# A change to a kernel

A Trainium2 kernel in Tile for eight cores. Each change is traced through the code before it is run; then its result is given, and at the end why.

## The reference

~~~python
import numpy as np
import jax
import jax.numpy as jnp
def _softmax(x, axis=-1):
    return jax.nn.softmax(x, axis=axis)
def _gelu(x):
    return jax.nn.gelu(x, approximate=True)
def _silu(x):
    return jax.nn.silu(x)
def _sigmoid(x):
    return jax.nn.sigmoid(x)
def _layernorm(x, axis=-1, eps=1e-05):
    m = jnp.mean(x, axis=axis, keepdims=True)
    v = jnp.var(x, axis=axis, keepdims=True)
    return (x - m) / jnp.sqrt(v + eps)
def _scatter_add(tgt, idx, src, axis=0):
    return tgt.at[idx].add(src)
def _segment_sum(src, seg, n):
    return jax.ops.segment_sum(src, seg, n)
kernel_name = 'mk_adj_resnorm_d1_adj_r2_4fba0b'
def setup_float32(seed: int=0):
    np.random.seed(seed)
    _w = jnp.asarray
    def _rec_inputs():
        import jax
        import jax.numpy as jnp
        _gk = jax.random.key(0)
        x = -0.001547 + 1.001 * jax.random.normal(jax.random.fold_in(_gk, 1), (2048, 64), jnp.float32)
        _w = (1.0 + jnp.arange(2048, dtype=jnp.float32)) ** (-0.5)
        _w = _w / _w.mean()
        _pij = jnp.clip(0.000976562 * _w[:, None] * _w[None, :], 0.0, 1.0)
        _a = jax.random.uniform(jax.random.fold_in(_gk, 2), (2048, 2048)) < _pij
        _a = jnp.logical_or(_a, jnp.eye(2048, dtype=bool))
        _af = _a.astype(jnp.float32)
        _af = _af * jax.random.uniform(jax.random.fold_in(_gk, 3), (2048, 2048), jnp.float32, 0.05, 1)
        adj = _af
        return (x, adj)
    x, adj = _rec_inputs()
    def _L0_gnn_setup():
        import jax, jax.numpy as jnp
        import numpy as np
        def _laplacian(A):
            d = jnp.sum(A, axis=-1)
            dinv = 1.0 / jnp.sqrt(d)
            return A * dinv[:, None] * dinv[None, :]
        def _poly(A, theta):
            t = jax.nn.sigmoid(theta)
            N = A.shape[-1]
            P = jnp.eye(N, dtype=A.dtype)
            seg = P
            for i in range(theta.shape[0]):
                seg = seg @ A
                P = P + seg * t[i]
            return P
        key = jax.random.key(0)
        k1, k2, k3, k4 = jax.random.split(key, 4)
        N, DIN, DOUT, K_CHEB = (2048, 64, 64, 2)
        return {'x': jax.random.normal(k1, (N, DIN), dtype=jnp.float32), 'A': jax.random.uniform(k2, (N, N), dtype=jnp.float32), 'theta': jax.random.normal(k3, (K_CHEB,), dtype=jnp.float32), 'W': jax.random.normal(k4, (DOUT, DIN), dtype=jnp.float32) / np.float32(np.sqrt(DIN)), 'b': jnp.zeros((DOUT,), dtype=jnp.float32), 'k': 4}
    _L0_gnn_all = _L0_gnn_setup()
    _L0_gnn_in = {k: v for k, v in _L0_gnn_all.items() if k in ('theta', 'W', 'b')}
    del _L0_gnn_all
    return {'x': x, 'adj': adj, 'L0_gnn_theta': _L0_gnn_in['theta'], 'L0_gnn_W': _L0_gnn_in['W'], 'L0_gnn_b': _L0_gnn_in['b']}
def reference_float32(x, adj, L0_gnn_theta, L0_gnn_W, L0_gnn_b):
    import jax
    import jax.numpy as jnp
    def _L0_gnn_ref(x, A, theta, W, b, k):
        import jax, jax.numpy as jnp
        import numpy as np
        def _laplacian(A):
            d = jnp.sum(A, axis=-1)
            dinv = 1.0 / jnp.sqrt(d)
            return A * dinv[:, None] * dinv[None, :]
        def _poly(A, theta):
            t = jax.nn.sigmoid(theta)
            N = A.shape[-1]
            P = jnp.eye(N, dtype=A.dtype)
            seg = P
            for i in range(theta.shape[0]):
                seg = seg @ A
                P = P + seg * t[i]
            return P
        S = _laplacian(A)
        S = _poly(S, theta)
        S = _laplacian(S)
        rank = jnp.argsort(jnp.argsort(-S, axis=-1), axis=-1)
        mask = jnp.where(rank < k, jnp.float32(1.0), jnp.float32(0.0))
        S = S * mask
        x = S @ x
        return x @ W.T + b
    x = _layernorm(x + _L0_gnn_ref(x, adj, L0_gnn_theta, L0_gnn_W, L0_gnn_b, 4), axis=-1)
    return x
_drawn_inputs = setup_float32
def setup_float32(seed=0):
    import zlib
    import numpy as np
    out = dict(_drawn_inputs(seed))
    spreads = {'L0_gnn_b': (0.0, 0.1)}
    factors = {'L0_gnn_theta': 64.0}
    for name, (base, spread) in spreads.items():
        noise = np.random.default_rng([zlib.crc32(name.encode()), seed]).standard_normal(out[name].shape)
        drawn = base * np.exp(spread * noise) if base else spread * noise
        out[name] = jnp.asarray(drawn.astype(out[name].dtype))
    for name, factor in factors.items():
        out[name] = (out[name] * factor).astype(out[name].dtype)
    return out
def setup_inputs():
    return {k: jnp.asarray(v).astype(jnp.bfloat16) for k, v in setup_float32(0).items()}
def reference(**inputs):
    out = reference_float32(**{k: v.astype(jnp.float32) for k, v in inputs.items()})
    return jax.tree.map(lambda v: v.astype(jnp.bfloat16), out)
~~~

## The kernel

This version passes the check below.

~~~python
import concourse.bass as bass
from concourse import mybir
from concourse.masks import make_identity
F32 = mybir.dt.float32
BF = mybir.dt.bfloat16
U32 = mybir.dt.uint32
I32 = mybir.dt.int32
ALU = mybir.AluOpType
ACTF = mybir.ActivationFunctionType
N, P, KT, D = 2048, 128, 16, 64
def input_shard_spec():
    return {"adj": (("core_a", "core_b", "hbm"), None)}
def kernel(tc, ins, outs):
    nc = tc.nc
    x, adj = ins["x"], ins["adj"]
    theta, W, b = ins["L0_gnn_theta"], ins["L0_gnn_W"], ins["L0_gnn_b"]
    out = outs[0]
    groups = [list(range(8))]
    with (
        tc.sbuf_pool(name="sb", bufs=1) as sb,
        tc.psum_pool(name="ps", bufs=1) as ps,
        tc.tile_pool(name="dr", bufs=1, space=bass.MemoryType.DRAM) as dr,
        tc.manual_schedule(engines={mybir.EngineType.PE, mybir.EngineType.DVE, mybir.EngineType.Activation, mybir.EngineType.SP, mybir.EngineType.Pool}),
    ):
        aown = sb.tile([P, 2, N], BF, name="aown")
        A0 = [[sb.tile([P, 8, 258], BF, name=f"A0_{t}{h}") for h in range(2)] for t in range(2)]
        A = [[sb.tile([P, 8, 512], BF, name=f"A{n}_{t}") for t in range(2)] for n in range(1, 4)]
        th = sb.tile([P, 2], BF, name="th")
        nc.scalar.dma_start(out=th[:], in_=theta[:].unsqueeze(0).broadcast_to([P, 2]))
        nc.scalar.preload_act_table(ACTF.Sigmoid)
        OWN = [(0, 512), (512, 512), (1024, 512), (1536, 256), (1792, 256)]
        for c0, w in OWN:
            nc.sync.dma_start(out=aown[:, :, c0 : c0 + w], in_=adj[:, c0 : c0 + w].rearrange("(t p) c -> p t c", p=P))
        wz = sb.tile([P, 512], BF, name="wz")
        nc.vector.memset(wz[:], 0.0)
        wbd = sb.tile([P, 2, D], BF, name="wbd")
        xa = sb.tile([P, KT, D], BF, name="xa")
        brow = sb.tile([P, D], BF, name="brow")
        xown = sb.tile([P, 2, D], BF, name="xown")
        nc.vector.memset(wbd[:], 0.0)
        for h in range(2):
            nc.sync.dma_start(out=wbd[h * D : (h + 1) * D, h, :], in_=W[:, :])
        nc.sync.dma_start(
            out=xa[:, 0:12, :].rearrange("p (g k) d -> p g k d", k=4), in_=x[0:1536, :].rearrange("(g p k) d -> p g k d", p=P, k=4)
        )
        nc.sync.dma_start(out=xa[:, 12:16, :], in_=x[1536:N, :].rearrange("(k p) d -> p k d", p=P))
        own = nc.vector.partition_id() * 256
        def keep_warm(n, i):
            warm = ps.tile([P, 512], F32, name=f"warm{i}", tag="acc", bufs=5)
            for _ in range(n):
                nc.tensor.matmul(warm[:], wz[:, :P], wz[:], start=True, stop=True)
        keep_warm(5, 0)
        ident = sb.tile([P, P], BF, name="ident")
        make_identity(nc, ident[:])
        cmat = sb.tile([P, P], BF, name="cmat")
        nc.vector.memset(cmat[:], 0.0)
        for h in range(2):
            nc.vector.memset(cmat[h * D : (h + 1) * D, h * D : (h + 1) * D], -1.0 / D)
        nc.vector.tensor_add(cmat[:], cmat[:], ident[:])
        ones = sb.tile([P, 1], BF, name="ones")
        nc.vector.memset(ones[:], 1.0)
        t01 = sb.tile([P, 2], F32, name="t01")
        nc.scalar.activation(t01[:], th[:], ACTF.Sigmoid)
        nc.scalar.preload_act_table(ACTF.Abs_reciprocal_sqrt)
        onec = sb.tile([P, 1], F32, name="onec")
        nc.vector.memset(onec[:], 1.0)
        epsc = sb.tile([P, 1], F32, name="epsc")
        nc.vector.memset(epsc[:], 1e-5)
        rdall = sb.tile([P, 8, 2], F32, name="rdall")
        gall = sb.tile([P, 8, 2], F32, name="gall")
        crow = sb.tile([P, 8, 256], F32, name="crow")
        oall = [sb.tile([P, 8 * D], BF, name=f"oall{t}") for t in range(2)]
        with (
            tc.collective(
                replica_groups=groups,
                shared_outs=[rdall[:], gall[:], crow[:], oall[0][:], oall[1][:]]
                + [A0[t][h][:] for t in range(2) for h in range(2)]
                + [A[n][t][:] for n in range(3) for t in range(2)],
                sems=17,
            ) as cc,
        ):
            nsem = iter(range(5, 17))
            def share(n, t, c0, w):
                dst = A[n - 1][t][:, :, c0 : c0 + w] if n else A0[t][c0 // 256][:, :, :w]
                sem = cc.sems[next(nsem)]
                src = aown[:, t, n * 512 + c0 : n * 512 + c0 + w]
                cc.remote_dma_broadcast_einops(dst, src, remote_sem=sem, repeat="R p c -> S p R c")
                cc.wait_inc(sem, 16, acquire=[dst])
            rev = sb.tile([P, N], I32, name="rev")
            nc.gpsimd.iota(rev[:], pattern=[[-1, N]], base=N - 1, channel_multiplier=0)
            AT = [sb.tile([P, 4, 256], BF, name=f"AT{q}") for q in range(4)]
            at = lambda k, t: AT[k // 4][:, k % 4, t * P : (t + 1) * P]
            pd = ps.tile([P, 2], F32, name="pd", tag="sp")
            def dmm(k0, k1):
                for t in range(2):
                    for k in range(k0, k1):
                        nc.tensor.matmul(
                            pd[:, t : t + 1], at(k, t), ones[:], start=(k == 0 and t == 0), stop=False, skip_group_check=True
                        )
            pts = {}
            def transposes(pi):
                c0, w = OWN[pi]
                for t in range(2):
                    pt = pts[pi, t] = ps.tile([P, 4, P], BF, name=f"pt{pi}{t}", tag="acc", bufs=5)
                    for k in range(w // P):
                        nc.tensor.transpose(pt[:, k, :], aown[:, t, c0 + k * P : c0 + (k + 1) * P], ident[:])
            def evac(copy, pi, t):
                c0, w = OWN[pi]
                k0 = c0 // P
                copy(AT[k0 // 4][:, k0 % 4 : k0 % 4 + w // P, t * P : (t + 1) * P], pts[pi, t][:, : w // P, :])
            ra = sb.tile([P, 2], F32, name="ra")
            vcopy, acopy = nc.vector.tensor_copy, nc.scalar.copy
            transposes(0)
            evac(vcopy, 0, 0)
            evac(vcopy, 0, 1)
            transposes(1)
            evac(vcopy, 1, 0)
            hold = sb.tile([P, 1], BF, name="hold")
            nc.gpsimd.tensor_copy(hold[:], at(4, 0)[:, 0:1])
            share(0, 0, 0, 256)
            evac(acopy, 1, 1)
            transposes(2)
            nc.vector.tensor_reduce(ra[:], aown[:, :, 1536:1792], axis=mybir.AxisListType.X, op=ALU.add)
            evac(acopy, 2, 0)
            evac(vcopy, 2, 1)
            dmm(0, 4)
            transposes(4)
            evac(acopy, 4, 0)
            evac(vcopy, 4, 1)
            dmm(4, 8)
            dmm(8, 12)
            rah = sb.tile([P, 2, 2], BF, name="rah")
            nc.gpsimd.tensor_copy(rah[:, 0, :], ra[:])
            nc.gpsimd.tensor_tensor(rah[:, 1, :], ra[:], rah[:, 0, :], op=ALU.subtract)
            for h in range(2):
                nc.tensor.matmul(pd[:], ident[:], rah[:, h, :], start=False, stop=False, skip_group_check=True)
            dmm(14, 16)
            wT = sb.tile([P, P], BF, name="wT")
            xT = [sb.tile([P, 4, P], BF, name=f"xT{h}") for h in range(2)]
            pwT = ps.tile([P, P], F32, name="pwT", tag="acc", bufs=5)
            nc.tensor.matmul(pwT[:], wbd[:].rearrange("p h d -> p (h d)"), cmat[:], start=True, stop=True)
            px = [ps.tile([P, 4, P], BF, name=f"pxT{h}", tag="tr", bufs=2) for h in range(2)]
            def xt(h):
                for kk in range(4):
                    k = h * 8 + kk * 2
                    nc.tensor.transpose(px[h][:, kk, :], xa[:, k : k + 2, :].rearrange("p k d -> p (k d)"), ident[:])
            xt(0)
            transposes(3)
            xt(1)
            rdo = sb.tile([P, 2], F32, name="rdo")
            nc.vector.reciprocal(rdo[:], pd[:])
            nc.vector.tensor_copy(wT[:], pwT[:])
            down = sb.tile([P, 2], F32, name="down")
            nc.vector.tensor_copy(down[:], pd[:])
            acopy(xT[0][:], px[0][:])
            evac(vcopy, 3, 1)
            evac(vcopy, 3, 0)
            cc.remote_dma_broadcast_einops(rdall[:], rdo[:], remote_sem=cc.sems[0], repeat="R p c -> S p R c")
            cc.wait_inc(cc.sems[0], 16, acquire=[rdall[:]])
            rd = rdall[:].rearrange("p r t -> p (r t)")
            share(0, 1, 0, 256)
            share(0, 0, 256, 256)
            share(0, 1, 256, 256)
            fac = sb.tile([P, 512], F32, name="fac")
            nc.gpsimd.tensor_scalar(
                fac[:], rev[:, 1536:], 2.0**-22, 1.0 - 2.0**-12 - 511 * 2.0**-22, op0=ALU.mult, op1=ALU.add
            )
            dinvo = sb.tile([P, 2], F32, name="dinvo")
            nc.scalar.activation(dinvo[:], down[:], ACTF.Abs_reciprocal_sqrt)
            zd = dr.tile([1536, D], BF, name="zd")
            zs = sb.tile([P, 12, D], BF, name="zs")
            zb = sb.tile([P, 4, D], BF, name="zb")
            def z_part(h):
                pz = ps.tile([P, 8, D], F32, name=f"pz{h}", tag="tr", bufs=2)
                for kk in range(4):
                    nc.tensor.matmul(pz[:, kk * 2 : kk * 2 + 2, :], xT[h][:, kk, :], wT[:], start=True, stop=True)
                return pz
            pz = [z_part(0)]
            sd = sb.tile([P, 8, 2], F32, name="sd")
            ATs = [sb.tile([P, 256], BF, name=f"ATs{k}") for k in range(KT)]
            def scale(*ks):
                for k in ks:
                    for cs in (slice(0, P), slice(P, 256)) if k == 0 else (slice(0, 256),):
                        nc.vector.tensor_scalar(ATs[k][:, cs], AT[k // 4][:, k % 4, cs], rd[:, k : k + 1], None, op0=ALU.mult)
            def vec_hi(dst, src):
                nc.vector.tensor_copy(dst[:, :, 0], src)
            def vec_lo(dst, src):
                nc.vector.tensor_sub(dst[:, :, 1], src, dst[:, :, 0])
            nc.scalar.activation(sd[:], rdall[:], ACTF.Abs_reciprocal_sqrt)
            vu = [A0[t][0][:, :, 256:258] for t in range(2)]
            scale(0, 2, 4)
            vec_hi(vu[0], sd[:, :, 0])
            vec_lo(vu[0], sd[:, :, 0])
            scale(6)
            vec_hi(vu[1], sd[:, :, 1])
            scale(8)
            vec_lo(vu[1], sd[:, :, 1])
            scale(10, 12, 14, 1, 3, 5, 7, 9, 11, 13, 15)
            rdt = sb.tile([P, KT], F32, name="rdt")
            nc.vector.tensor_scalar(rdt[:], rd, t01[:, 1:2], None, op0=ALU.mult)
            ATt = [sb.tile([P, P], BF, name=f"ATt{k}") for k in range(KT)]
            T = [sb.tile([P, N], F32, name=f"T{t}") for t in range(2)]
            def T_act(t):
                nc.scalar.activation(T[t][:], aown[:, t, :], ACTF.Copy, scale=t01[:, 0:1])
            def T_diag(t):
                blk = T[t][:, bass.ds(own + t * P, P)]
                nc.vector.scalar_tensor_tensor(blk, ident[:], down[:, t : t + 1], blk, op0=ALU.mult, op1=ALU.add)
            pieces = [(t, n * 512, 512) for n in range(3) for t in range(2)] + [(0, 1536, 256), (0, 1792, 256), (1, 1536, 256), (1, 1792, 192), (1, 1984, 64)]
            cva = [sb.tile([P, 24], F32, name=f"cva{t}") for t in range(2)]
            tails = [sb.tile([P, 512 + 24 * t], F32, name=f"tail{t}") for t in range(2)]
            cvb = [sb.tile([P, 24], F32, name="cvb0")[:], tails[1][:, 512:]]
            slots = [cva[t][:, n * 8 : n * 8 + 8] for n in range(3) for t in range(2)]
            slots += [cvb[t][:, 8 * j : 8 * j + 8] for t, j in ((0, 1), (0, 2), (1, 1), (1, 2))]
            accs = {}
            Thl = sb.tile([P, 2, 256], BF, name="Thl")
            KO = list(range(0, KT, 2)) + list(range(1, KT, 2))
            def mm0(*ks, h, ride):
                for k in ks:
                    for t in range(2):
                        if (t, h) not in accs:
                            accs[t, h] = ps.tile([P, 512], F32, name=f"acc{t}{h}", tag="acc", bufs=5)
                        w = 258 if ride else 256
                        nc.tensor.matmul(
                            accs[t, h][:, :w],
                            ATs[k][:, t * P : (t + 1) * P],
                            A0[k % 2][h][:, k // 2, :w],
                            start=(k == 0),
                            stop=(k == KT - 1),
                            skip_group_check=True,
                        )
            def vec_mm(*ks, h, vec):
                for t in range(2):
                    for k in ks:
                        nc.tensor.matmul(
                            accs[t, h][:, 256:258], ATs[k][:, t * P : (t + 1) * P], vec[:, k // 2, :], start=False, stop=False, skip_group_check=True
                        )
            def hsum(h, nm):
                r = sb.tile([P, 2], F32, name=nm)
                for t in range(2):
                    nc.vector.tensor_reduce(r[:, t : t + 1], accs[t, h][:, 256:258], axis=mybir.AxisListType.X, op=ALU.add)
                return r
            def mm(pi, i0=0, i1=KT):
                t, c0, w = pieces[pi]
                n, o = divmod(c0, 512)
                pre = c0 >= 1792 and t == 1
                if i0 == 0:
                    accs[pi] = ps.tile([P, 512], F32, name=f"acc{pi}", tag="acc", bufs=5)
                    if pre:
                        for j in range(2):
                            nc.tensor.matmul(accs[pi][:, :w], ident[:], Thl[:, j, c0 - 1792 : c0 - 1792 + w], start=(j == 0), stop=False)
                for i in range(i0, i1):
                    k = KO[i]
                    nc.tensor.matmul(
                        accs[pi][:, :w],
                        ATt[k][:] if pre else ATs[k][:, t * P : (t + 1) * P],
                        A[n - 1][k % 2][:, k // 2, o : o + w],
                        start=(i == 0 and not pre),
                        stop=(i == KT - 1),
                    )
            crf = crow[:].rearrange("p r c -> p (r c)")
            crt = sb.tile([P, 512], F32, name="crt")
            uas = {}
            def post_add(pi, hs=(0,)):
                t, c0, w = pieces[pi]
                if hs[0] == 0:
                    uas[pi] = sb.tile([P, 512], F32, name=f"ua{pi}", tag="ua", bufs=5)
                for h in hs:
                    src = accs[pi, h][:, :256] if pi < 2 else accs[pi][:, :w]
                    cs = slice(h * 256, h * 256 + 256) if pi < 2 else slice(0, w)
                    tt = T[t][:, c0 + cs.start : c0 + cs.stop]
                    nc.vector.scalar_tensor_tensor(uas[pi][:, cs], src, t01[:, 1:2], tt, op0=ALU.mult, op1=ALU.add)
            scs = {}
            def post_mul(pi, eng):
                t, c0, w = pieces[pi]
                if c0 >= 1536:
                    scs[pi] = tails[t][:, c0 - 1536 : c0 - 1536 + w]
                else:
                    sc = sb.tile([P, 512], F32, name=f"sc{pi}", tag="sc", bufs=3)
                    scs[pi] = sc[:]
                src = uas[pi] if pi in uas else accs[pi]
                cr = crt[:, c0 - 1536 : c0 - 1536 + w] if c0 >= 1536 else crf[:, c0 : c0 + w]
                eng.tensor_tensor(scs[pi], src[:, :w], cr, op=ALU.mult)
            def post_tag(pi):
                t, c0, w = pieces[pi]
                si = scs[pi].bitcast(I32)
                nc.vector.scalar_tensor_tensor(si, si, -N, rev[:, c0 : c0 + w], op0=ALU.bitwise_and, op1=ALU.bitwise_or)
            def post_max(pi):
                nc.vector.max(slots[pi], scs[pi])
            mm0(0, 2, 4, h=0, ride=False)
            acopy(xT[1][:], px[1][:])
            pz.append(z_part(1))
            T_act(0)
            T_act(1)
            for k in range(KT):
                nc.scalar.activation(ATt[k][:], AT[k // 4][:, k % 4, P:], ACTF.Copy, scale=rdt[:, k : k + 1])
            mm0(*KO[3:], h=0, ride=True)
            vec_mm(0, 2, 4, h=0, vec=vu[0])
            share(1, 0, 0, 256)
            pu = hsum(0, "pu")
            cc.remote_dma_broadcast_einops(gall[:], pu[:], remote_sem=cc.sems[1], repeat="R p c -> S p R c")
            cc.wait_inc(cc.sems[1], 16, acquire=[gall[:]])
            share(1, 0, 256, 256)
            share(1, 1, 0, 512)
            share(2, 0, 0, 256)
            s1 = sb.tile([P, 2], F32, name="s1")
            nc.vector.tensor_scalar(s1[:], pu[:], t01[:, 0:1], None, op0=ALU.mult)
            vw = [sb.tile([P, 8, 2], BF, name="vw0"), A0[1][1][:, :, 256:258]]
            for f in (vec_hi, vec_lo):
                for t in range(2):
                    f(vw[t], gall[:, :, t])
            T_diag(0)
            T_diag(1)
            post_add(0)
            post_add(1)
            mm0(*KO[:8], h=1, ride=False)
            mm0(*KO[8:], h=1, ride=True)
            vec_mm(*KO[:8], h=1, vec=vw[0])
            pw = hsum(1, "pw")
            s2 = sb.tile([P, 2], F32, name="s2")
            nc.vector.scalar_tensor_tensor(s2[:], pw[:], t01[:, 1:2], s1[:], op0=ALU.mult, op1=ALU.add)
            s3 = sb.tile([P, 2], F32, name="s3")
            nc.vector.tensor_mul(s3[:], s2[:], dinvo[:])
            d2i = sb.tile([P, 2], F32, name="d2i")
            nc.scalar.activation(d2i[:], s3[:], ACTF.Abs_reciprocal_sqrt, bias=onec[:])
            co = sb.tile([P, 2], F32, name="co")
            nc.vector.tensor_mul(co[:], d2i[:], dinvo[:])
            ico = sb.tile([P, 2], F32, name="ico")
            c2 = sb.tile([P, 2, 2], BF, name="c2")
            nc.vector.tensor_copy(c2[:, :, 0], co[:])
            nc.vector.tensor_sub(c2[:, :, 1], co[:], c2[:, :, 0])
            nc.vector.reciprocal(ico[:], co[:])
            mm(2, 0, 7)
            pc = ps.tile([P, 256], F32, name="pc", tag="sp")
            for t in range(2):
                for h in range(2):
                    nc.tensor.matmul(
                        pc[:, t * P : (t + 1) * P], c2[:, t, h : h + 1].broadcast_to([P, P]), ident[:], start=(h == 0), stop=(h == 1)
                    )
            crown = sb.tile([P, 256], F32, name="crown")
            nc.scalar.copy(crown[:], pc[:])
            cc.remote_dma_broadcast_einops(crow[:], crown[:], remote_sem=cc.sems[2], repeat="R p c -> S p R c")
            cc.wait_inc(cc.sems[2], 16, acquire=[crow[:]])
            share(2, 0, 256, 256)
            share(2, 1, 0, 512)
            share(3, 0, 0, 512)
            share(3, 1, 0, 512)
            mm(2, 7)
            acopy(zs[:, 0:8, :], pz[0][:])
            acopy(zs[:, 8:12, :], pz[1][:, 0:4, :])
            acopy(zb[:], pz[1][:, 4:8, :])
            nc.sync.dma_start(out=zd[:].rearrange("(g p k) d -> p g k d", p=P, k=4), in_=zs[:].rearrange("p (g k) d -> p g k d", k=4))
            own_sp = nc.sync.partition_id() * 256
            nc.sync.dma_start(out=brow[:], in_=b[:].unsqueeze(0).broadcast_to([P, D]))
            nc.sync.dma_start(out=xown[:], in_=x[bass.ds(own_sp, 256), :].rearrange("(t p) d -> p t d", p=P))
            xb = sb.tile([P, 2, D], F32, name="xb")
            xc = sb.tile([P, 2, D], F32, name="xc")
            xhl = sb.tile([P, 2, 2, D], BF, name="xhl")
            def residual():
                for t in range(2):
                    nc.gpsimd.tensor_tensor(xb[:, t, :], xown[:, t, :], brow[:], op=ALU.add)
                sx = sb.tile([P, 2], F32, name="sx")
                nx = sb.tile([P, 2], F32, name="nx")
                for t in range(2):
                    nc.scalar.activation(xc[:, t, :], xb[:, t, :], ACTF.Copy, accum_out=sx[:, t : t + 1])
                nc.gpsimd.tensor_scalar(nx[:], sx[:], -1.0 / D, None, op0=ALU.mult)
                nc.gpsimd.tensor_tensor(nx[:], nx[:], ico[:], op=ALU.mult)
                for t in range(2):
                    nc.scalar.activation(xc[:, t, :], xb[:, t, :], ACTF.Identity, bias=nx[:, t : t + 1], scale=ico[:, t : t + 1])
                nc.scalar.copy(xhl[:, 0], xc[:])
                nc.gpsimd.tensor_tensor(xhl[:, 1], xc[:], xhl[:, 0], op=ALU.subtract)
            def gather(t):
                nc.vector.max(cvb[t][:, 0:8], cva[t][:])
                yield
                idx = sb.tile([P, 4], U32, name=f"idx{t}")
                nc.vector.tensor_scalar(
                    idx[:], cvb[t][:, 0:4].bitcast(U32), N - 1, N - 1, op0=ALU.bitwise_and, op1=ALU.bitwise_xor
                )
                zg = sb.tile([P, 4, D], BF, name=f"zg{t}")
                for j in range(4):
                    nc.gpsimd.indirect_dma_start(
                        out=zg[:, j, :], out_offset=None, in_=zd[:], in_offset=bass.IndirectOffsetOnAxis(ap=idx[:, j : j + 1], axis=0)
                    )
                yield zg
            def select(t):
                vf = sb.tile([P, 8], F32, name=f"vf{t}")
                nc.vector.max(vf[:], tails[1][:, 448:] if t else cvb[0])
                return vf[:, 3:4]
            def mask(t, thr):
                m = sb.tile([P, 512], BF, name=f"m{t}")
                for hs in (slice(0, 384), slice(384, 512)):
                    yield m
                    nc.vector.scalar_tensor_tensor(m[:, hs], tails[t][:, hs], thr, tails[t][:, hs], op0=ALU.is_ge, op1=ALU.mult)
                yield m
            def weights(t, thr, eng=None):
                wa = sb.tile([P, 4], F32, name=f"wa{t}")
                v4 = cvb[t][:, 0:4]
                if eng is None:
                    nc.vector.scalar_tensor_tensor(wa[:], v4, thr, v4, op0=ALU.is_ge, op1=ALU.mult)
                else:
                    eng.tensor_scalar(wa[:], v4, thr, None, op0=ALU.is_ge)
                    eng.tensor_tensor(wa[:], v4, wa[:], op=ALU.mult)
                return wa
            def early(t, wa, zg):
                pr = [sb.tile([P, 2, D], BF, name=f"pr{t}{h}") for h in range(2)]
                for h in range(2 - t):
                    js = slice(2 * h, 2 * h + 2)
                    nc.gpsimd.tensor_tensor(pr[h][:], zg[:, js, :], wa[:, js].unsqueeze(2).broadcast_to([P, 2, D]), op=ALU.mult)
                if t:
                    for j in range(2, 4):
                        nc.vector.tensor_scalar(pr[1][:, j - 2, :], zg[:, j, :], wa[:, j : j + 1], None, op0=ALU.mult)
                return pr
            def tail_pe(t, m, pr):
                mT = sb.tile([P, 4, P], BF, name=f"mT{t}")
                py = ps.tile([P, D], F32, name=f"py{t}", tag="acc", bufs=5)
                pm = [ps.tile([P, 4, P], BF, name=f"pm{t}{h}", tag="tr", bufs=2) for h in range(2)]
                for k in range(4):
                    nc.tensor.transpose(pm[k // 2][:, k, :], m[:, k * P : (k + 1) * P], ident[:])
                nc.scalar.copy(mT[:, :2, :], pm[0][:, :2, :])
                for k in range(2, 4):
                    copy = nc.vector.tensor_copy if t else nc.scalar.copy
                    copy(mT[:, k, :], pm[1][:, k, :])
                for j in range(2):
                    nc.tensor.matmul(py[:], ident[:], xhl[:, j, t, :], start=(j == 0), stop=False)
                for j in range(4):
                    nc.tensor.matmul(py[:], ident[:], pr[j // 2][:, j % 2, :], start=False, stop=False)
                for k in range(4):
                    nc.tensor.matmul(py[:], mT[:, k, :], zb[:, k, :], start=False, stop=(k == 3))
                yield py
            def finish(t, py):
                sq = sb.tile([P, D], F32, name=f"sq{t}")
                ss = sb.tile([P, 1], F32, name=f"ss{t}")
                nc.scalar.activation(sq[:], py[:], ACTF.Square, scale=co[:, t : t + 1], accum_out=ss[:])
                rs = sb.tile([P, 1], F32, name=f"rs{t}")
                nc.scalar.activation(rs[:], ss[:], ACTF.Abs_reciprocal_sqrt, scale=1.0 / D, bias=epsc[:])
                yield
                o = sb.tile([P, D], BF, name=f"o{t}")
                nc.vector.tensor_scalar(o[:], py[:], co[:, t : t + 1], rs[:], op0=ALU.mult, op1=ALU.mult)
                cc.remote_dma_broadcast_einops(oall[t][:], o[:], remote_sem=cc.sems[3 + t], repeat="R (q k) d -> S (R q) (k d)", sizes={"k": 8})
                cc.wait_inc(cc.sems[3 + t], 16, acquire=[oall[t][:]])
            def seq(*fs):
                for f, a in fs:
                    f(a)
            def vmul(pi):
                post_mul(pi, nc.vector)
            post_add(0, (1,))
            post_add(1, (1,))
            def tail_prep():
                nc.gpsimd.tensor_copy(Thl[:, 0, :], T[1][:, 1792:])
                nc.gpsimd.tensor_tensor(Thl[:, 1, :], T[1][:, 1792:], Thl[:, 0, :], op=ALU.subtract)
                nc.gpsimd.tensor_tensor(crt[:], crf[:, 1536:], fac[:], op=ALU.mult)
            for pi in range(3, 9):
                mm(pi)
            def pmul(pi):
                post_mul(pi, nc.gpsimd)
            post_add(2)
            seq((vmul, 0), (pmul, 1), (post_tag, 0), (vmul, 2), (post_max, 0), (post_tag, 1), (post_add, 3), (post_max, 1))
            seq((pmul, 3),)
            tail_prep()
            for pi in (9, 10):
                mm(pi)
            seq((post_tag, 2), (post_max, 2), (post_tag, 3), (post_max, 3))
            seq((post_add, 4), (vmul, 4), (post_tag, 4), (post_max, 4))
            residual()
            *_, zg0 = gather(0)
            seq((post_add, 5), (vmul, 5), (post_tag, 5), (post_add, 6), (post_max, 5), (vmul, 6))
            ga = gather(1)
            next(ga)
            post_max(6)
            zg1 = next(ga)
            seq((post_add, 7), (vmul, 7), (post_max, 7))
            thr0 = select(0)
            g0 = mask(0, thr0)
            next(g0)
            next(g0)
            post_add(8)
            m0 = next(g0)
            vmul(8)
            wa0 = weights(0, thr0)
            pr0 = early(0, wa0, zg0)
            seq((post_max, 8), (vmul, 9), (post_max, 9), (vmul, 10))
            thr1 = select(1)
            m1 = list(mask(1, thr1))[0]
            wa1 = weights(1, thr1, nc.gpsimd)
            pr1 = early(1, wa1, zg1)
            py0 = list(tail_pe(0, m0, pr0))[-1]
            f0 = finish(0, py0)
            next(f0)
            py1 = list(tail_pe(1, m1, pr1))[-1]
            list(f0)
            list(finish(1, py1))
        ov = out.rearrange("(r t q k) d -> t r q (k d)", t=2, q=16, k=8)
        for t in range(2):
            nc.sync.dma_start(out=ov[t], in_=oall[t][:])
~~~

## The check

Each version is built for the chip and then run in the instruction-level simulator with its race detector on. The run must end, and the outputs must be finite and agree with the reference within bounds. A version can fail by a data race, a semaphore race, a deadlock, NaN or inf, wrong values, a read of memory that it has not written, or a refusal by the build. The simulator fills memory that was never written with NaN and refuses most reads of bytes that still belong to an earlier tile. Tile gives a tile its slot at its first write; tiles of one tag take their slots in the order in which the code first writes them, while other ready work may be reordered; a deadlock over slots is found when the kernel is built.

## Change 1, to the kernel above

~~~diff
--- before.py
+++ after.py
@@ -488,6 +488,6 @@
             py1 = list(tail_pe(1, m1, pr1))[-1]
             list(f0)
             list(finish(1, py1))
-        ov = out.rearrange("(r t q k) d -> t r q (k d)", t=2, q=16, k=8)
+        ov = out.rearrange("(t p k) d -> t p (k d)", t=2, k=8)
         for t in range(2):
             nc.sync.dma_start(out=ov[t], in_=oall[t][:])
~~~

### Trace

1. The diff has one hunk with one altered line. The view `out.rearrange("(r t q k) d -> t r q (k d)", t=2, q=16, k=8)` becomes `out.rearrange("(t p k) d -> t p (k d)", t=2, k=8)`. It touches the DRAM destination of the two final DMAs, `nc.sync.dma_start(out=ov[t], in_=oall[t][:])`, and the row index of `out`. No pool tag, PSUM bank, semaphore or SBUF tile is altered.

2. Shapes and legality. `out` has 2048 rows of D=64. The old view has r = 2048/(2·16·8) = 8, so `ov[t]` is [8, 16, 512]. The new view has p = 2048/(2·8) = 128, so `ov[t]` is [128, 512]. The merge `(k d)` is contiguous, because k steps 64 elements and d steps 1. The source `oall[t]` is `[P, 8 * D]` = [128, 512] BF, so the element counts agree at 65536 and the dtype is unchanged. The largest address is 1·65536 + 127·512 + 511 = 131071, the last element of `out`, so nothing is out of bounds. Every element of `out` is still named exactly once over t=0 and t=1. Could the build refuse the new shape? It equals the source shape exactly, and the last dim is one contiguous run of 512, so no refusal follows.

3. Ordering. Does the new view make the two stores overlap? t=0 covers rows 0 to 1023 and t=1 rows 1024 to 2047, which are disjoint. The reads of `oall[t]` follow `cc.wait_inc(cc.sems[3 + t], 16, acquire=[oall[t][:]])` exactly as before. The Trainium skill's page on DMA says two DMAs through the same engine are not ordered in their writes. With disjoint destinations that matters nothing here. No wait was removed or added.

4. What lies in `oall[t]`? In `finish`, `cc.remote_dma_broadcast_einops(oall[t][:], o[:], ..., repeat="R (q k) d -> S (R q) (k d)", sizes={"k": 8})` takes the o of each rank R, [128, 64], and splits its partition as q·8 + k with q in 0..15. It lands at partition R·16 + q, columns k·64 + d. So partition j of `oall[t]` holds rank j // 16, local rows (j % 16)·8 to +7 of half t.

5. Which global rows are those? `adj` is sharded by rows; `own = nc.vector.partition_id() * 256`, and `xown` comes from `x[bass.ds(own_sp, 256), :].rearrange("(t p) d -> p t d", p=P)`. So half t of rank R holds global rows R·256 + t·128 + (0..127). Partition R·16 + q, block k of `oall[t]` is therefore global row R·256 + t·128 + q·8 + k. The old view, with `(r t q k)`, addresses exactly that row.

6. Where does the new view put it? It addresses t·1024 + p·8 + k with p = R·16 + q, which is t·1024 + R·128 + q·8 + k. By hand, first trip: t=0, R=0 goes to rows 0..127, correct. t=0, R=1 belongs at rows 256..383 and goes to 128..255. A middle one, t=0, R=4, belongs at 1024..1151 and goes to 512..639. t=1, R=0 belongs at 128..255 and goes to 1024..1151. The last, t=1, R=7, belongs at 1920..2047 and goes to 1024 + 896 = 1920, correct.

7. Does any other line compensate? In blocks of 128, the right index is 2R + t and the new one is 8t + R. Equality needs R = 7t, so only (0,0) and (7,1) agree; 14 of 16 blocks are misplaced. The hunk changes neither the `repeat` string nor the input shard, and `input_shard_spec` names only `adj`. Nothing reorders the rows afterwards, since these DMAs are the last instructions.

8. Would the check's bounds hide it? Each output row is a layernorm of its own random x row plus its own graph term, with values of order 1. Swapped rows are essentially unrelated, so the disagreement is of order 1 in most of the tensor. All values remain finite.

9. Weighing up: there is no new race, no semaphore change, no unwritten read and no illegal operand. The row permutation is certain on every schedule, so the forecast is that the run ends and the comparison fails on values, with 1792 of 2048 rows misplaced.

Verdict before the run: it gives wrong values (chance of passing: 2 in 100).

### Result

The version gave wrong values.

~~~text
AssertionError: relative error 1.317492e+00 > 2e-2
assert 1.3174924767694423 < 0.02
~~~

## Trying a fix

Steps 5 to 7 found this fault: relative error 1.317492e+00 against 2e-2 is their 14 misplaced blocks from the altered `ov` line. Keeping 128 partitions outermost needs a gather layout whose partition is the row within a half; `finish` and `ov` can both supply it.

~~~diff
--- before.py
+++ after.py
@@ -70,5 +70,5 @@
         gall = sb.tile([P, 8, 2], F32, name="gall")
         crow = sb.tile([P, 8, 256], F32, name="crow")
-        oall = [sb.tile([P, 8 * D], BF, name=f"oall{t}") for t in range(2)]
+        oall = [sb.tile([P, 8, D], BF, name=f"oall{t}") for t in range(2)]
         with (
             tc.collective(
@@ -436,5 +436,5 @@
                 o = sb.tile([P, D], BF, name=f"o{t}")
                 nc.vector.tensor_scalar(o[:], py[:], co[:, t : t + 1], rs[:], op0=ALU.mult, op1=ALU.mult)
-                cc.remote_dma_broadcast_einops(oall[t][:], o[:], remote_sem=cc.sems[3 + t], repeat="R (q k) d -> S (R q) (k d)", sizes={"k": 8})
+                cc.remote_dma_broadcast_einops(oall[t][:], o[:], remote_sem=cc.sems[3 + t], repeat="R p c -> S p R c")
                 cc.wait_inc(cc.sems[3 + t], 16, acquire=[oall[t][:]])
             def seq(*fs):
@@ -489,5 +489,5 @@
             list(f0)
             list(finish(1, py1))
-        ov = out.rearrange("(t p k) d -> t p (k d)", t=2, k=8)
+        ov = out.rearrange("(r t p) d -> t p r d", t=2, p=P)
         for t in range(2):
             nc.sync.dma_start(out=ov[t], in_=oall[t][:])
~~~

Partition p, block R of `oall[t]` now holds row R·256 + t·128 + p, and the new `ov[t]` names that row, with 128 partitions outermost. The repeat string is the one `rdall` and `crow` already use. Bytes per partition, counts of 16 and waits stay. The risk is the smaller run of 64 elements per block, 1024 runs per store, far below the 65,535 limit per engine. The pass is likely. Chance of passing: 93 in 100.

The patched version passed the check.

The run confirms that the patched layout and view give every row its place; the patched version was not run on a chip. The three hunks cure the fault together and add no order. They give up the change's contiguous run of 512 elements per partition, now eight runs of 64, and its `(t p k)` row order. "needs a gather layout whose partition is the row within a half" is too strong: owning local rows as q·16 + t·8 + k would also allow it (not run).

## Why change 1 failed

The rule comes from the code's own index arithmetic: the row that the gather lays at a partition and column block must be the row that `ov[t]` names there. Before the change, `"(r t q k) d -> t r q (k d)"` mirrored the split in the `repeat` string of `finish` and kept rank outside half, as the row shard of `adj` does. A chip would be harmed too: the permutation is in the DMA's address pattern and depends on no schedule (not run).

The trace in hindsight. The forecast before change 1 was right. Steps 4 to 6 decided it and hold: the layout of `oall[t]`, the global row, and the address under the new view. Recounted: 131071 is the last element, and 2R + t = 8t + R needs R = 7t, which leaves 14 blocks. Step 8 rested on an estimate, which the result bears out: two independent vectors of equal size would differ by about 1.41, times √(14/16) about 1.32, likely the source of the measured error. The patched version passed with the same ownership of rows, so the fault lay between the gather's layout and the final view.

To carry over. When a rearrange of the final output is changed, write the global row of one middle rank and half as the gather laid it down and as the new view addresses it; equal shapes and full coverage show nothing about order.
